# A change to a kernel

A Trainium2 kernel in Tile. Each change is traced through the code before it is run; then its result is given, and at the end why.

## The inputs

From the reference program:

~~~python
kernel_name = 'mk_gps_d4_gnn_r8_b511d7'
~~~

The reference program's inputs, by name, type and shape:

~~~text
x: float32 [512, 768]
src: int32 [8704]
dst: int32 [8704]
edge_attr_256: float32 [8704, 256]
edge_type_3: int32 [8704]
edge_type_4: int32 [8704]
L0_gnn_Wn: float32 [768, 768]
L0_gnn_bn: float32 [768]
L0_gnn_We: float32 [768, 256]
L0_gnn_be: float32 [768]
L0_gnn_W1: float32 [3, 768, 1536]
L0_gnn_b1: float32 [3, 768]
L0_gnn_ln_g: float32 [3, 768]
L0_gnn_ln_b: float32 [3, 768]
L0_gnn_W2: float32 [3, 768, 768]
L0_gnn_b2: float32 [3, 768]
L0_gnn_Wqkv: float32 [2304, 768]
L0_gnn_bqkv: float32 [2304]
L0_gnn_Wo: float32 [768, 768]
L0_gnn_bo: float32 [768]
L0_mix_qkv_w: float32 [2304, 768]
L0_mix_qkv_b: float32 [2304]
L0_mix_proj_w: float32 [768, 768]
L0_mix_proj_b: float32 [768]
L0_mix_rf: float32 [256, 96]
L0_ffn_Ws: float32 [768, 8]
L0_ffn_bs: float32 [8]
L0_ffn_W1: float32 [8, 768, 384]
L0_ffn_b1: float32 [8, 384]
L0_ffn_W2: float32 [8, 384, 768]
L0_ffn_b2: float32 [8, 768]
L1_gnn_W1: float32 [3, 768, 768]
L1_gnn_q1: float32 [768, 4]
L1_gnn_k1: float32 [768, 4]
L1_gnn_b1: float32 [768]
L1_gnn_W2: float32 [3, 768, 768]
L1_gnn_q2: float32 [768, 1]
L1_gnn_k2: float32 [768, 1]
L1_gnn_b2: float32 [768]
L1_mix_W_qkv: float32 [768, 2304]
L1_mix_W_proj: float32 [768, 768]
L1_mix_b_proj: float32 [768]
L1_mix_gamma: float32 [768]
L1_mix_beta: float32 [768]
L1_mix_random_features: float32 [256, 64]
L1_ffn_in_weight: float32 [384, 768]
L1_ffn_in_bias: float32 [384]
L1_ffn_out_weight: float32 [384, 768]
L2_gnn_W1: float32 [4, 768, 768]
L2_gnn_root1: float32 [768, 768]
L2_gnn_b1: float32 [768]
L2_gnn_W2: float32 [4, 768, 768]
L2_gnn_root2: float32 [768, 768]
L2_gnn_b2: float32 [768]
L2_gnn_W3: float32 [4, 768, 768]
L2_gnn_root3: float32 [768, 768]
L2_gnn_b3: float32 [768]
L2_mix_w_qkv: float32 [768, 2304]
L2_mix_w_proj: float32 [768, 768]
L2_mix_b_proj: float32 [768]
L2_ffn_Wg: float32 [768, 8]
L2_ffn_W1: float32 [8, 768, 384]
L2_ffn_b1: float32 [8, 384]
L2_ffn_W2: float32 [8, 384, 768]
L2_ffn_b2: float32 [8, 768]
L3_gnn_W_fc: float32 [64, 64]
L3_gnn_attn_l: float32 [12, 64]
L3_gnn_attn_r: float32 [12, 64]
L3_gnn_W_res: float32 [64, 64]
L3_mix_w_qkv: float32 [768, 2304]
L3_mix_w_proj: float32 [768, 768]
L3_mix_b_proj: float32 [768]
L3_ffn_gate_weight: float32 [16, 768]
L3_ffn_Wg: float32 [16, 3072, 768]
L3_ffn_Wu: float32 [16, 3072, 768]
L3_ffn_Wd: float32 [16, 768, 3072]
L3_ffn_Ws_g: float32 [1536, 768]
L3_ffn_Ws_u: float32 [1536, 768]
L3_ffn_Ws_d: float32 [768, 1536]
~~~

## The kernel

This version passes the check below. Parts that the changes do not touch are left out, as marked.

~~~python
from contextlib import ExitStack
import numpy as np
import concourse.bass as bass
import concourse.tile as tile
from concourse import mybir
from concourse._compat import with_exitstack
from concourse.masks import make_identity
F32 = mybir.dt.float32
BF16 = mybir.dt.bfloat16
I16 = mybir.dt.int16
I32 = mybir.dt.int32
AF = mybir.ActivationFunctionType
OP = mybir.AluOpType
AX = mybir.AxisListType
PSUM = bass.MemoryType.PSUM
DRAM = bass.MemoryType.DRAM
P = 128
N = 512
NT = N // P
D = 768
KC = D // P
HW = 384
NE = 8704
EJ = NE // P
WB = 2304
# ... lines 26 to 50 left out
def _layout(i):
# ... lines 52 to 55 left out
    def col(name, m):
        cols[name] = m
# ... lines 58 to 122 left out
    at, off = {}, 0
    for n, m in cols.items():
        at[n] = (off, m.shape[1])
# ... lines 126 to 128 left out
class Net:
    def __init__(self, ctx, tc, dram, at, out):
        self.tc, self.nc, self.d, self.at, self.out = tc, tc.nc, dram, at, out
        nc = self.nc
        self.cw = ExitStack()
        self.wp = self.cw.enter_context(tc.tile_pool(name="wp", bufs=6, side="right"))
        self.keep = ctx.enter_context(tc.tile_pool(name="keep", bufs=1))
# ... lines 136 to 138 left out
        self.dp = ctx.enter_context(tc.tile_pool(name="dp", bufs=1, space=DRAM))
# ... lines 140 to 152 left out
        self.which = 0
# ... lines 154 to 159 left out
        self.io16 = keep.tile([P, 16], F32, name="io16")
        nc.gpsimd.iota(self.io16, pattern=[[1, 16]], base=0, channel_multiplier=0, allow_small_or_imprecise_dtypes=True)
        self.io8 = self.io16[:, :8]
# ... lines 163 to 167 left out
        with tc.tile_pool(name="init", bufs=1) as ip:
# ... lines 169 to 175 left out
    def ps(self):
        return self.pp.tile([P, 512], F32, tag="ps", name="ps")
    def col(self, name, k=0, n=1, parts=P):
        o, w = self.at[name]
        assert k + n <= w
        return self.cols[:parts, o + k : o + k + n]
# ... lines 182 to 192 left out
    def wk(self, ap):
        return self.w(ap).rearrange("p (k n) -> p k n", k=KC)
    def wr(self, ap, pool=None):
        return self.w(ap, pool).rearrange("p (k n) -> p k n", k=3)
# ... lines 197 to 200 left out
    def bias(self, ap, n=D):
# ... lines 202 to 221 left out
        self.nc.gpsimd.dma_start(t, bass.AP(tensor=ap.tensor, offset=ap.offset, ap=[[0, P], [1, D]]))
        return t
    def fm(self, blocks, xT, done, nbs=None):
        for nb in range(blocks.shape[0]) if nbs is None else nbs:
# ... lines 226 to 230 left out
    def tm(self, blocks, xT, done, bias=None, nbs=None, bias_at=0):
        for nb in range(blocks.shape[0]) if nbs is None else nbs:
# ... lines 233 to 241 left out
    def acc(self, out, pairs):
        for n, (a, b) in enumerate(pairs):
            self.nc.tensor.matmul(out, a, b, start=n == 0, stop=n == len(pairs) - 1)
    def tr(self, out, in_):
        k = in_.shape[0]
        self.nc.tensor.transpose(out, in_, self.ident[:k, :k])
# ... lines 248 to 253 left out
    def to_tm(self, xT, done):
        for t in range(NT):
            for nb in range(2):
                p = self.ps()
                for f in range(3):
                    self.tr(p[:, f * P : (f + 1) * P], xT[:, nb * 3 + f, t * P : (t + 1) * P])
# ... lines 260 to 262 left out
    def norm(self, x, out):
# ... lines 264 to 271 left out
        nc.scalar.activation(rs, mv[:, :, 1], AF.Sqrt, bias=self.eps)
        nc.vector.reciprocal(rs, rs)
        for t in range(NT):
            nc.vector.tensor_scalar(out[:, t, :], x[:, t, :], mv[:, t, 0:1], rs[:, t : t + 1], OP.subtract, OP.mult)
    def add_x(self, t, nb, p):
        xs = self.x[:, t, nb * HW : (nb + 1) * HW]
        self.nc.vector.tensor_add(xs, xs, p)
    def counts(self, c0, g0):
        nc, tc, d = self.nc, self.tc, self.d
        self.T16 = self.dp.tile([NT, P, N], I16, name="T16")
        self.R16 = self.dp.tile([NT, P, 3, N], I16, name="R16")
        self.S32 = self.dp.tile([NT, P, 4, N], F32, name="S32")
        AT = g0.tile([P, NT, N], F32, name="AT")
        with ExitStack() as c:
# ... lines 286 to 291 left out
            raw = sp.tile([P, 4, EJ], I32, name="so")
# ... lines 293 to 296 left out
            add = one.tile([P, EJ], F32, name="add")
            for n, ((e, u), (f, v)) in enumerate((((3, 0), (3, 1)), ((3, 2), (3, 3)), ((2, 0), (2, 1)))):
                nc.vector.tensor_scalar(worth[:, n, :], ind[:, f, :], float(v), BASE, OP.is_equal, OP.mult)
                nc.vector.tensor_scalar(add, ind[:, e, :], float(u), None, OP.is_equal)
                nc.vector.tensor_add(worth[:, n, :], worth[:, n, :], add)
# ... lines 302 to 323 left out
            def finish(h, t, n, a1, b1, a0, b0):
# ... lines 325 to 327 left out
                if n < 2:
                    S = made["S"]
                    nc.vector.tensor_add(S[:, 2 * n, :], a1, a0)
                    nc.vector.scalar_tensor_tensor(S[:, 2 * n + 1, :], b1, 2 * OFF, b0, OP.add, OP.add)
                    return
                S = made["S"]
                R = res.tile([P, 3, N], I16, name="R")
# ... lines 335 to 339 left out
                nc.vector.scalar_tensor_tensor(b1, b1, 2 * OFF, b0, OP.add, OP.add)
                nc.scalar.copy(R[:, 1, :], b1)
                nc.vector.tensor_sub(a1, A, a1)
                nc.vector.tensor_sub(R[:, 2, :], a1, b1)
# ... lines 344 to 349 left out
            for h in range(2):
                digit = {}
                for g in range(2):
# ... lines 353 to 355 left out
                    for j in range(g * HJ, (g + 1) * HJ):
# ... lines 357 to 359 left out
                        for n in range(3):
                            nc.vector.tensor_scalar(so[:, n, :], io[:, h * 256 : (h + 1) * 256], ind[:, 0, j : j + 1],
                                                    worth[:, n, j : j + 1], OP.is_equal, OP.mult)
# ... lines 363 to 365 left out
                    for (t, n), p in acc.items():
# ... lines 367 to 369 left out
                        nc.scalar.activation(part, s, AF.Identity, scale=1.0 / BASE, bias=self.shift)
# ... lines 371 to 375 left out
                        nc.vector.tensor_scalar(hi, part, MAGIC, -MAGIC, OP.add, OP.add)
                        nc.vector.scalar_tensor_tensor(lo, hi, -BASE, s, OP.mult, OP.add)
# ... lines 378 to 381 left out
        after = c0.enter_context(tc.tile_pool(name="g0_t", bufs=1))
        deg = after.tile([P, N], F32, name="deg")
        EFT = after.tile([P, 2, N], F32, name="EFT")
        tmp = after.tile([P, P], F32, name="tmp")
# ... lines 386 to 396 left out
        for f in range(KC):
            p = self.ps()
            self.acc(p, [(we[:, k, f * P : (f + 1) * P], EFT[:, k, :]) for k in range(2)])
            nc.vector.scalar_tensor_tensor(EFP[:, f, :], deg, self.col("g0_be", f), p, OP.mult, OP.add)
        return AT, EFP
    def mix0(self, xnT):
# ... lines 403 to 405 left out
        with ExitStack() as outer, ExitStack() as c:
            attn = outer.enter_context(tc.tile_pool(name="m0_attn", bufs=1)).tile([P, NT, D], F32, name="attn")
            one = c.enter_context(tc.tile_pool(name="m0_one", bufs=1))
            two = c.enter_context(tc.tile_pool(name="m0_two", bufs=2))
# ... lines 410 to 419 left out
            self.tm(d["m0_wqkv"], xs, put_v, self.bias(d["m0_bv"]), nbs=(4, 5), bias_at=2 * D)
            for g in range(2):
                qk = one.tile([97, 2, 4, N], F32, name="qk")
                for s, b in ((0, "m0_bq"), (1, "m0_bk")):
                    w = self.wk(d["m0_wqkv"][2 * s + g, 0])
                    sq = []
                    for h in range(4):
# ... lines 427 to 429 left out
                        nc.vector.tensor_scalar(q, p[:96], self.col(b, g * 4 + h, 1, 96), scale, OP.add, OP.mult)
# ... lines 431 to 437 left out
                for h in range(4):
                    hh = g * 4 + h
                    fk = two.tile([P, NT, 256], F32, name="fk")
                    for u in range(2):
                        p = self.ps()
                        for t in range(2):
                            at = slice((2 * u + t) * P, (2 * u + t + 1) * P)
                            self.acc(p[:, t * 256 : (t + 1) * 256], [(qk[:, 1, h, at], rf)])
# ... lines 446 to 457 left out
                    for m in range(2):
                        self.tr(p[:, m * 97 : (m + 1) * 97], kvT[:, m * P : (m + 1) * P])
# ... lines 460 to 468 left out
                    nc.vector.tensor_mul(attn[:, :, hh * 96 : (hh + 1) * 96], p[:, :, :96],
                                         r.to_broadcast([P, NT, 96]))
            c.close()
            self.project(outer, attn, "m0")
    def project(self, c, attn, m, done=None):
        aT = c.enter_context(self.tc.tile_pool(name=m + "_aT", bufs=1)).tile([P, KC, N], F32, name="aT")
        self.to_fm(attn, aT)
        self.tm(self.d[m + "_wp"], self.chunks(aT), done or self.add_x, self.bias(self.d[m + "_bp"]))
    def gnn0(self, nodesT, xnT, AT, EFP):
        nc, tc, d = self.nc, self.tc, self.d
        with ExitStack() as c:
# ... lines 480 to 483 left out
            self.fm(d["g0_wn"], self.chunks(xnT),
                    lambda f, p: nc.vector.tensor_scalar(nodesT[:, f, :], p, self.col("g0_bn", f), None, OP.add))
            self.to_tm(nodesT, put_nodes)
            with tc.tile_pool(name="g0_l", bufs=1) as lp:
                for l in range(3):
                    aggT = lp.tile([P, KC, N], F32, name="aggT")
                    h = lp.tile([P, NT, D], F32, name="h")
                    hT = lp.tile([P, KC, N], F32, name="hT")
# ... lines 492 to 495 left out
                    self.tm(d["g0_w1"][l], self.chunks(nodesT) + self.chunks(aggT),
                            lambda t, nb, p: self.copy(h[:, t, nb * HW : (nb + 1) * HW], p),
                            self.bias(d["g0_b1"][l : l + 1]))
                    self.norm(h, h)
                    for f in range(KC):
                        p = self.ps()
                        for t in range(NT):
                            self.tr(p[:, t * P : (t + 1) * P], h[:, t, f * P : (f + 1) * P])
                        nc.scalar.activation(hT[:, f, :], p, AF.Relu, bias=self.col("g0_lb", l * KC + f),
                                             scale=self.col("g0_lg", l * KC + f))
                    self.fm(d["g0_w2"][l], self.chunks(hT),
                            lambda f, p: nc.vector.scalar_tensor_tensor(
                                nodesT[:, f, :], p, self.col("g0_b2", l * KC + f), nodesT[:, f, :], OP.add, OP.add))
                    self.to_tm(nodesT, put_nodes)
            nc.gpsimd.tensor_add(self.x, self.x, nodes)
    def attention0(self, nodesT):
        nc, tc, d = self.nc, self.tc, self.d
        ns = self.chunks(nodesT)
        with ExitStack() as c:
            att = c.enter_context(tc.tile_pool(name="g0_att", bufs=1))
            two = c.enter_context(tc.tile_pool(name="g0_two", bufs=2))
            v = att.tile([P, NT, D], F32, name="v")
            aT = att.tile([96, 8, N], F32, name="aT")
            self.tm(d["g0_wqkv"], ns, lambda t, nb, p: self.copy(v[:, t, (nb - 4) * HW : (nb - 3) * HW], p),
                    self.bias(d["g0_bv"]), nbs=(4, 5), bias_at=2 * D)
            for g in range(2):
                qk = att.tile([96, 2, 4, N], F32, name="qk")
                for s, b, scale in ((0, "g0_bq", 96 ** -0.5), (1, "g0_bk", 1.0)):
                    w = self.wk(d["g0_wqkv"][2 * s + g, 0])
                    for h in range(4):
                        p = self.ps()
                        self.acc(p[:96], [(w[:, k, h * 96 : (h + 1) * 96], ns[k]) for k in range(KC)])
                        nc.vector.tensor_scalar(qk[:, s, h, :], p[:96], self.col(b, g * 4 + h, 1, 96), scale,
                                                OP.add, OP.mult)
                for h in range(4):
                    pr = two.tile([P, NT, N], F32, name="pr")
                    prT = two.tile([P, NT, N], F32, name="prT")
                    st = self.small.tile([P, NT, 2], F32, name="sm")
                    for t in range(NT):
# ... lines 535 to 538 left out
                        nc.scalar.activation(pr[:, t, :], p, AF.Exp, bias=m, accum_out=s)
                        nc.vector.reciprocal(s, s)
                        nc.vector.tensor_scalar(pr[:, t, :], pr[:, t, :], s, None, OP.mult)
                    for m in range(NT):
                        p = self.ps()
                        for t in range(NT):
                            self.tr(p[:, t * P : (t + 1) * P], pr[:, t, m * P : (m + 1) * P])
                        self.copy(prT[:, m, :], p)
                    hh = g * 4 + h
                    p = self.ps()
                    self.acc(p[:96], [(v[:, m, hh * 96 : (hh + 1) * 96], prT[:, m, :]) for m in range(NT)])
                    self.copy(aT[:, hh, :], p[:96])
            bo = self.bias(d["g0_bo"])
            for nb in range(2):
                ws = [self.w(d["g0_wo"][nb, g])[:96, : 4 * HW].rearrange("p (h n) -> p h n", h=4) for g in range(2)]
                for t in range(NT):
                    p = self.ps()
                    self.acc(p[:, :HW], [(aT[:, h, t * P : (t + 1) * P], ws[h // 4][:, h % 4, :]) for h in range(8)]
                             + [(self.spread(0), bo[:, nb * HW : (nb + 1) * HW])])
# ... lines 558 to 564 stand in the diff
            xn = one.tile([P, NT, D], F32, name="xn")
# ... lines 566 to 573 stand in the diff
            p = self.ps()
            self.acc(p[:E], [(wg[:, k, :], xs[k]) for k in range(KC)])
            loT = one.tile([E, N], F32, name="loT")
            if bs is None:
                nc.vector.tensor_copy(loT, p[:E])
            else:
                nc.vector.tensor_scalar(loT, p[:E], self.col(bs, 0, 1, E), None, OP.add)
            p = self.ps()
            for t in range(NT):
                self.tr(p[:, t * E : (t + 1) * E], loT[:, t * P : (t + 1) * P])
            lo = one.tile([P, NT, E], F32, name="lo")
            nc.vector.tensor_copy(lo, p[:, : NT * E].rearrange("p (t e) -> p t e", t=NT))
            m = one.tile([P, NT, 1], F32, name="m")
            nc.vector.tensor_reduce(m, lo, AX.X, OP.max)
            mb = m.to_broadcast([P, NT, E])
            g = one.tile([P, NT, E], F32, name="g")
            nc.vector.tensor_tensor(g, lo, mb, OP.is_equal)
            nc.vector.scalar_tensor_tensor(g, g, -100.0, self.io8[:, None, :].to_broadcast([P, NT, E]), OP.mult, OP.add)
            least = one.tile([P, NT, 1], F32, name="least")
            nc.vector.tensor_reduce(least, g, AX.X, OP.min)
            nc.vector.tensor_tensor(g, g, least.to_broadcast([P, NT, E]), OP.is_equal)
            gb = one.tile([P, NT, E], BF16, name="gb")
            nc.vector.tensor_copy(gb, g)
            p = self.ps()
            gf = gb.rearrange("p t e -> p (t e)")
            self.acc(p[:, :32], [(self.lower, gf)])
            self.acc(p[:, 32:64], [(self.onesb, gf)])
            cum = one.tile([P, NT + 1, E], F32, name="cum")
            nc.vector.memset(cum[:, 0, :], 0.0)
            for t in range(NT):
# ... lines 604 to 633 stand in the diff
            for t in range(NT):
                nc.vector.tensor_scalar(spot[:, t, :], io, place[:, t, :], None, OP.is_equal)
            p = self.ps()
            for i in range(NB):
                self.acc(p[:, 2 * i : 2 * i + 2], [(spot[:, t, i * P : (i + 1) * P], self.number[:, t, :]) for t in range(NT)])
            sums = one.tile([P, NB], F32, name="sums")
# ... lines 640 to 661 stand in the diff
            nc.scalar.activation(ex, ex, AF.Exp)
            pr = one.tile([P, NT, 1], F32, name="pr")
            nc.vector.tensor_reduce(pr, ex, AX.X, OP.add)
            nc.vector.reciprocal(pr, pr)
            nc.vector.tensor_mul(g, g, pr.to_broadcast([P, NT, E]))
            gT = one.tile([8, N], F32, name="gT")
            p = self.ps()
# ... lines 669 to 693 stand in the diff
                    for j in range(3):
                        self.tr(p[:, j * P : (j + 1) * P], xb[:, (k + j) * P : (k + j + 1) * P])
# ... lines 696 to 702 stand in the diff
                hT = two.tile([P, 3, P], F32, name="hT")
                p = self.ps()
# ... lines 705 to 734 stand in the diff
        with self.tc.tile_pool(name="mk", bufs=2) as mp:
            for s in range(NT):
                for r in range(R):
                    has = mp.tile([P, N], F32, name="has")
                    nc.vector.tensor_scalar(has, C[:, s, r, :], 1.0, None, OP.min)
                    p = self.ps()
                    for t in range(NT):
                        self.tr(p[:, t * P : (t + 1) * P], has[:, t * P : (t + 1) * P])
                    nc.vector.tensor_scalar(mask[:, :, r, s * P : (s + 1) * P],
                                            p.rearrange("p (t s) -> p t s", t=NT), BIG, -BIG, OP.mult, OP.add)
        return mask
    def edge_softmax(self, c, qk, qk3, C, mask, R, H, name):
        nc = self.nc
        one = c.enter_context(self.tc.tile_pool(name=name + "_es1", bufs=1))
        two = c.enter_context(self.tc.tile_pool(name=name + "_es2", bufs=2))
# ... lines 750 to 753 left out
        rows = one.tile([96, N], BF16, name="rows")
        mid = one.tile([2 * R * H, N], BF16, name="mid")
        nc.gpsimd.memset(rows, 0.0)
        for r in range(R):
            for h in range(H):
                b = self.ps()
                self.acc(b, [(self.spread(H + h), qk3[:, r, :])])
                for t in range(NT):
                    nc.vector.tensor_tensor_reduce(junk, b, mask[:, t, r, :], 1.0, -3e38, OP.add, OP.max,
                                                   top[:, t, r, h : h + 1])
        low = one.tile([P, NT, R, H], F32, name="low")
        nc.vector.tensor_add(top, top, q)
        nc.vector.tensor_scalar(low, top, 0.2, None, OP.mult)
        nc.vector.tensor_max(top, top, low)
# ... lines 768 to 774 left out
        nc.vector.scalar_tensor_tensor(m, m, -BIG / 100, m, OP.is_gt, OP.mult)
        k2 = one.tile([P, NT, R, H], F32, name="k2")
        nc.vector.tensor_scalar(k2, k, 0.2, None, OP.mult)
        qm = one.tile([P, NT, 2, R, H], F32, name="qm")
        for r in range(R):
            nc.vector.tensor_sub(qm[:, :, 0, r, :], q[:, :, r, :], m)
            nc.vector.scalar_tensor_tensor(qm[:, :, 1, r, :], q[:, :, r, :], 0.2, m, OP.mult, OP.subtract)
        n = 2 * R * H
        p = self.ps()
        for t in range(NT):
            self.tr(p[:n, t * P : (t + 1) * P], qm[:, t].rearrange("p a r h -> p (a r h)"))
        rest = two.tile([P, N], F32, name="e0")
        self.parts(rows, p[:n], rest[:n], mid, self.copies, nc.vector.tensor_sub)
        def head(h):
            out = []
            for r in range(R):
                b = []
                for a in range(2):
                    j = (a * R + r) * H + h
                    b.append(self.ps())
                    self.acc(b[a], [(self.spread(j), rows)])
                ws = []
                for s in range(NT):
# ... lines 798 to 801 left out
                    nc.scalar.activation(e0, b[0], AF.Exp, bias=k[:, s, r, h : h + 1])
                    nc.scalar.activation(e1, b[1], AF.Exp, bias=k2[:, s, r, h : h + 1])
                    nc.vector.tensor_max(e0, e0, e1)
                    nc.vector.scalar_tensor_tensor(w, e0, 1.0, C[:, s, r, :], OP.min, OP.mult)
# ... lines 806 to 808 left out
    def mix1(self, xn, xnT):
        nc, tc, d = self.nc, self.tc, self.d
        xs = self.chunks(xnT)
        with ExitStack() as c:
            one = c.enter_context(tc.tile_pool(name="m1_one", bufs=1))
            two = c.enter_context(tc.tile_pool(name="m1_two", bufs=2))
# ... lines 815 to 825 left out
            for g in range(2):
# ... lines 827 to 835 left out
                for h in range(6):
                    hh, o = g * 6 + h, h % 2
                    fk = two.tile([P, NT, 256], F32, name="fk")
                    for u in range(2):
                        p = self.ps()
                        for t in range(2):
                            at = slice((2 * u + t) * P, (2 * u + t + 1) * P)
                            self.acc(p[:, t * 256 : (t + 1) * 256], [(ext[:, 1, h, at], rf[:, o, :])])
# ... lines 844 to 861 left out
                    nc.vector.tensor_scalar(r, p[:, :, 64:65], 256e-6, None, OP.add)
                    nc.vector.reciprocal(r, r)
                    nc.vector.tensor_mul(attn[:, :, hh * 64 : (hh + 1) * 64], p[:, :, :64],
                                         r.to_broadcast([P, NT, 64]))
# ... lines 866 to 868 left out
            def put_y(t, nb, p):
                at = slice(nb * HW, (nb + 1) * HW)
                nc.vector.tensor_add(y[:, t, at], xn[:, t, at], p)
# ... lines 872 to 877 left out
    def rgat(self, xT, C, mask, l, H, done):
        nc, tc, d = self.nc, self.tc, self.d
        F = D // H
        with ExitStack() as c:
# ... lines 882 to 887 left out
            wq = self.col(f"g1_qk{l}", 0, KC * 2 * H).rearrange("p (k h) -> p k h", k=KC)
            with tc.tile_pool(name=f"g1_{l}x", bufs=1) as xp:
                for r in range(3):
# ... lines 891 to 904 left out
                    for t in range(NT):
                        self.tr(p[:, t * 2 * H : (t + 1) * 2 * H], qkT[:, t * P : (t + 1) * P])
# ... lines 907 to 910 left out
            for h in range(H):
                w = head(h)
                pairs = [(r, s) for r in range(3) for s in range(NT)]
                for t in range(NT):
                    at = slice(t * P, (t + 1) * P)
                    z = self.small.tile([P, 1], F32, name="z")
                    parts = [(0, F + 1)] if H > 1 else [(HW, D + 1), (0, HW)]
                    for n, (a, b) in enumerate(parts):
                        p = self.ps()
                        self.acc(p[:, : b - a], [(w[r][s][:, at], xr[:, r, s, h, a:b]) for r, s in pairs])
                        if n == 0:
                            nc.vector.tensor_scalar(z, p[:, b - a - 1 : b - a], 1e-16, None, OP.add)
                            nc.vector.reciprocal(z, z)
                        done(t, h * F + a, p[:, : min(b, F) - a], z)
    def gnn1(self, xnT):
        nc, tc, d = self.nc, self.tc, self.d
        with ExitStack() as c:
# ... lines 928 to 933 left out
            b1 = self.bcast(one, d["g1_b1"], "bias")
            def put(t, o, p, z):
                at = slice(o, o + p.shape[1])
                nc.vector.scalar_tensor_tensor(h[:, t, at], p, z, b1[:, at], OP.mult, OP.add)
            self.rgat(xnT, C, mask, 1, 4, put)
            hT = c.enter_context(tc.tile_pool(name="g1_hT", bufs=1)).tile([P, KC, N], F32, name="hT")
            with tc.tile_pool(name="g1_ex", bufs=2) as xp:
                for t in range(NT):
# ... lines 942 to 944 left out
                    nc.vector.tensor_scalar(ex, ex, -1.0, None, OP.add)
                    nc.vector.scalar_tensor_tensor(h[:, t, :], h[:, t, :], 0.0, ex, OP.max, OP.add)
                self.to_fm(h, hT)
            b2 = self.bcast(one, d["g1_b2"], "bias")
            for t in range(NT):
                nc.gpsimd.tensor_add(self.x[:, t, :], self.x[:, t, :], b2)
            def put2(t, o, p, z):
                xs = self.x[:, t, o : o + p.shape[1]]
                nc.vector.scalar_tensor_tensor(xs, p, z, xs, OP.mult, OP.add)
            self.rgat(hT, C, mask, 2, 1, put2)
    def ffn1(self):
        nc, tc, d = self.nc, self.tc, self.d
        with tc.tile_pool(name="f1", bufs=1) as one:
            xn = one.tile([P, NT, D], F32, name="xn")
            xnT = one.tile([P, KC, N], F32, name="xnT")
            self.norm(self.x, xn)
            self.to_fm(xn, xnT)
            w1, w2 = self.wk(d["f1_w1"]), self.wr(d["f1_w2"])
            hT = one.tile([P, 3, N], F32, name="hT")
            for f in range(3):
                p = self.ps()
                self.acc(p, [(w1[:, k, f * P : (f + 1) * P], xnT[:, k, :]) for k in range(KC)])
                nc.scalar.activation(hT[:, f, :], p, AF.Gelu, bias=self.col("f1_b1", f))
            for t in range(NT):
                for nb in range(2):
                    p = self.ps()
                    self.acc(p[:, :HW], [(hT[:, k, t * P : (t + 1) * P], w2[:, k, nb * HW : (nb + 1) * HW])
                                         for k in range(3)])
                    self.add_x(t, nb, p[:, :HW])
    def mix2(self, xnT):
        nc, tc, d = self.nc, self.tc, self.d
        xs = self.chunks(xnT)
        with ExitStack() as c:
            one = c.enter_context(tc.tile_pool(name="m2_one", bufs=1))
            two = c.enter_context(tc.tile_pool(name="m2_two", bufs=3))
# ... lines 980 to 984 left out
            def elu1(out, p):
# ... lines 986 to 989 left out
                nc.vector.scalar_tensor_tensor(out, p, 0.0, e[:, :n], OP.max, OP.add)
# ... lines 991 to 996 left out
            for f in range(KC):
                p = self.ps()
                self.acc(p[:, : P + 1], [(k[:, t, f * P : (f + 1) * P], v[:, t, f, :]) for t in range(NT)])
                for a in range(2):
                    rows = slice(64 * a, 64 * a + 64)
                    self.copy(kv[rows, f, rows], p[rows, rows])
                    self.copy(kv[rows, f, P + a : P + a + 1], p[rows, P : P + 1])
            for t in range(NT):
                for f in range(KC):
# ... lines 1006 to 1009 left out
                    nc.vector.tensor_mul(attn[:, t, f * P : (f + 1) * P].rearrange("p (a d) -> p a d", a=2),
                                         p[:, :P].rearrange("p (a d) -> p a d", a=2), z.to_broadcast([P, 2, 64]))
            self.project(c, attn, "m2")
    def gnn2(self, xn, xnT):
        nc, tc, d = self.nc, self.tc, self.d
        with ExitStack() as c:
            one = c.enter_context(tc.tile_pool(name="g2_one", bufs=1))
            two = c.enter_context(tc.tile_pool(name="g2_two", bufs=2))
# ... lines 1018 to 1026 left out
            h, hT = xn, xnT
            for l in range(3):
                outs = [self.ps() for _ in range(KC)]
                def product(blocks, xT, first, last):
                    for nb in range(2):
                        w = self.wk(blocks[nb, 0])
# ... lines 1033 to 1044 left out
                held = gather(0)
                for r in range(4):
                    after = gather(r + 1) if r < 3 else None
                    product(d[f"g2_w{l + 1}"][r], held, False, r == 3)
                    held = after
                new = two.tile([P, KC, N], F32, name="new")
                for f in range(KC):
                    nc.scalar.activation(new[:, f, :], outs[f], AF.Relu if l < 2 else AF.Identity,
                                         bias=self.col(f"g2_b{l + 1}", f))
                hT = new
# ... lines 1055 to 1058 left out
    def mix3(self, xnT):
        nc, tc, d = self.nc, self.tc, self.d
        xs = self.chunks(xnT)
        with ExitStack() as c:
            one = c.enter_context(tc.tile_pool(name="m3_one", bufs=1))
            two = c.enter_context(tc.tile_pool(name="m3_two", bufs=2))
# ... lines 1065 to 1095 left out
    def gnn3(self, xnT):
        nc, tc, d = self.nc, self.tc, self.d
        H, E = 12, 64
        with ExitStack() as c:
            one = c.enter_context(tc.tile_pool(name="g3_one", bufs=1))
            two = c.enter_context(tc.tile_pool(name="g3_two", bufs=2))
# ... lines 1102 to 1126 left out
            for n, a in enumerate(("g3_ar", "g3_al")):
                at = self.bcast(two, d[a], "at").rearrange("p (h e) -> p h e", h=H)
                for t in range(NT):
                    pr = two.tile([P, H, E], F32, name="pr")
# ... lines 1131 to 1154 left out
            held = head(0)[0]
            for h in range(H):
                after = head(h + 1)[0] if h + 1 < H else None
                gather(h, held)
                held = after
            for t in range(NT):
                nc.vector.scalar_tensor_tensor(self.x[:, t, :], res[:, t, :], 0.0, self.x[:, t, :], OP.max, OP.add)
    def ffn3(self):
        nc, tc, d = self.nc, self.tc, self.d
        NX, CAP = 16, 64
        with ExitStack() as c:
            one = c.enter_context(tc.tile_pool(name="f3_one", bufs=1))
            two = c.enter_context(tc.tile_pool(name="f3_two", bufs=2))
            sp = c.enter_context(tc.tile_pool(name="f3_s", bufs=6))
            self.cw.close()
            self.wp = c.enter_context(tc.tile_pool(name="f3_w", bufs=10, side="right"))
            xn = one.tile([P, NT, D], F32, name="xn")
# ... lines 1172 to 1185 left out
            before = one.tile([P, NT, N], BF16, name="before")
            for t in range(NT):
                nc.vector.tensor_scalar(before[:, t, :], io, me[:, t : t + 1], None, OP.is_lt)
            above = one.tile([P, NT, NX], F32, name="above")
# ... lines 1190 to 1215 left out
            def way(q):
# ... lines 1217 to 1225 left out
            def back(q, t):
# ... lines 1227 to 1268 left out
            def down(q, n, h, wd, po):
# ... lines 1270 to 1272 left out
                hT = two.tile([P, HW], F32, name="hT")
# ... lines 1274 to 1313 left out
            held = up(*steps[0], up_w(*steps[0]))
            for i, (q, n) in enumerate(steps):
# ... lines 1316 to 1321 left out
                after = up(*steps[i + 1], ws) if i + 1 < len(steps) else None
                down(q, n, held, wd, po)
                held = after
# ... lines 1325 to 1333 left out
def tile_net(ctx, tc, dram, at, out, only=ALL):
    net = Net(ctx, tc, dram, at, out)
    nc = tc.nc
    def normed(pool):
        xn = pool.tile([P, NT, D], F32, name="xn")
# ... lines 1339 to 1342 left out
    with ExitStack() as ck, ExitStack() as c0:
# ... lines 1344 to 1347 left out
        with tc.tile_pool(name="L0", bufs=1) as pool:
            xnT = pool.tile([P, KC, N], F32, name="xnT")
            with tc.tile_pool(name="L0n", bufs=1) as p2:
                xn = p2.tile([P, NT, D], F32, name="xn")
# ... lines 1352 to 1362 left out
    with tc.tile_pool(name="L1", bufs=1) as pool:
        xnT = pool.tile([P, KC, N], F32, name="xnT")
        with tc.tile_pool(name="L1n", bufs=1) as p2:
            xn = p2.tile([P, NT, D], F32, name="xn")
# ... lines 1367 to 1374 left out
    with tc.tile_pool(name="L2", bufs=1) as pool:
        xn, xnT = normed(pool)
# ... lines 1377 to 1382 left out
    with tc.tile_pool(name="L3", bufs=1) as pool:
        xnT = pool.tile([P, KC, N], F32, name="xnT")
        with tc.tile_pool(name="L3n", bufs=1) as p2:
            xn = p2.tile([P, NT, D], F32, name="xn")
# ... lines 1387 to 1397 left out
def build(arrays, at, only=ALL):
# ... lines 1399 to 1408 left out
def kernel(**inputs):
    from concourse.bass_utils import run_bass_kernel_spmd as _run
    arrays, at = _layout({k: np.asarray(v) for k, v in inputs.items()})
# ... lines 1412 to 1414 left out
~~~

## The check

Each version is built for the chip and then run in the instruction-level simulator with its race detector on. The run must end, and the outputs must be finite and agree with the reference within bounds. A version can fail by a data race, a semaphore race, a deadlock, NaN or inf, wrong values, a read of memory that it has not written, or a refusal by the build. The simulator fills memory that was never written with NaN and refuses most reads of bytes that still belong to an earlier tile. Tile gives a tile its slot at its first write; tiles of one tag take their slots in the order in which the code first writes them, while other ready work may be reordered; a deadlock over slots is found when the kernel is built. The race detector takes semaphore waits and drains, with what follows from them, as order. Queue order serves between TensorE's matmuls and transposes, except in the row-tile case below; on another engine it does not order a compute instruction's write after an earlier compute instruction's read, whatever the distance. It also counts as data races, when nothing orders them, two engines on one PSUM bank and 32-partition quadrant, reads included; two matmuls from different row tiles of one tiling mode into one bank and quadrant; and two Pool instructions in which different Q7 cores both read or both write the same 16 partitions, the cores being counted from each operand's start partition. A wait on an engine's compute instruction covers its earlier compute instructions. Most reads of SBUF or PSUM bytes last written under another tensor's name are refused, padding included.

## Change 1, to the kernel above

~~~diff
--- before.py
+++ after.py
@@ -558,7 +558,7 @@
                     self.add_x(t, nb, p[:, :HW])
     def moe(self, f, act, bs=None):
         nc, tc, d = self.nc, self.tc, self.d
-        E, NM, NB = 8, 3, 8 + 3
+        E, NA, NB = 8, 9, NT + 7
         with ExitStack() as c:
             one = c.enter_context(tc.tile_pool(name=f + "_one", bufs=1))
             two = c.enter_context(tc.tile_pool(name=f + "_two", bufs=2))
@@ -566,8 +566,9 @@
             xnT = one.tile([P, KC, N], F32, name="xnT")
             self.norm(self.x, xn)
             there = self.dp.tile([N, D], F32, name=f + "_there")
-            back = self.dp.tile([NB * P, D], F32, name=f + "_back")
+            back = self.dp.tile([(NB - 1) * P, D], F32, name=f + "_back")
             nc.scalar.dma_start(there.rearrange("(t p) d -> p t d", p=P), xn)
+            nc.scalar.dma_start(back[(NA - 1) * P :].rearrange("(t p) d -> p t d", p=P), xn[:, : NB - NA, :])
             self.to_fm(xn, xnT)
             xs = self.chunks(xnT)
             wg = self.col(f + "_wg", 0, KC * E).rearrange("p (k e) -> p k e", k=KC)
@@ -604,30 +605,30 @@
                 nc.vector.tensor_add(cum[:, t + 1, :], cum[:, t, :], p[:, 32 + t * E : 32 + (t + 1) * E])
             n = cum[:, NT, :]
             bl = one.tile([P, E], F32, name="bl")
-            nc.vector.tensor_scalar(bl, n, float(P), None, OP.is_gt)
-            for k in range(2, NT):
+            nc.vector.tensor_scalar(bl, n, 0.0, None, OP.is_gt)
+            for k in range(1, NT):
                 nc.vector.scalar_tensor_tensor(bl, n, float(k * P), bl, OP.is_gt, OP.add)
             end = one.tile([P, E], F32, name="end")
             nc.vector.tensor_tensor_scan(end, self.ones[:, :E], bl, 0.0, OP.mult, OP.add)
-            more = one.tile([P, 1], I32, name="more")
-            nc.vector.tensor_copy(more, end[:, E - 1 : E])
             beg = one.tile([P, E], F32, name="beg")
             nc.vector.tensor_sub(beg, end, bl)
             at = one.tile([P, NT, E], F32, name="at")
             nc.vector.tensor_add(at, cum[:, :NT, :], p[:, :32].rearrange("p (t e) -> p t e", t=NT))
-            far = one.tile([P, E], F32, name="far")
-            nc.vector.tensor_scalar(far, beg, float(E - 1), None, OP.add)
-            nc.vector.tensor_sub(far, far, self.io8)
-            nc.vector.tensor_scalar(far, far, float(P), None, OP.mult)
-            over = one.tile([P, NT, E], F32, name="over")
-            nc.vector.scalar_tensor_tensor(over, at, float(P), far[:, None, :].to_broadcast([P, NT, E]), OP.is_ge, OP.mult)
-            nc.vector.scalar_tensor_tensor(at, self.io8[:, None, :].to_broadcast([P, NT, E]), float(P), at, OP.mult, OP.add)
-            nc.vector.tensor_add(at, at, over)
+            nc.vector.scalar_tensor_tensor(at, beg[:, None, :].to_broadcast([P, NT, E]), float(P), at, OP.mult, OP.add)
             nc.vector.tensor_mul(at, at, g)
             place = one.tile([P, NT, 1], F32, name="place")
             nc.vector.tensor_reduce(place, at, AX.X, OP.add)
+            front = one.tile([P, NT, 1], F32, name="front")
+            nc.vector.tensor_scalar(front, place, float((NA - 1) * P), None, OP.is_lt)
+            behind = one.tile([P, NT, 1], F32, name="behind")
+            nc.vector.tensor_scalar(behind, place, float(NA * P), None, OP.is_ge)
+            left = one.tile([P, NT, 1], F32, name="left")
+            nc.vector.tensor_add(left, front, behind)
+            nc.vector.scalar_tensor_tensor(behind, behind, -float(P), place, OP.mult, OP.add)
             slot = one.tile([P, NT], I32, name="slot")
-            nc.vector.tensor_copy(slot, place[:, :, 0])
+            nc.vector.tensor_mul(slot, behind[:, :, 0], left[:, :, 0])
+            more = one.tile([P, 1], I32, name="more")
+            nc.vector.tensor_copy(more, end[:, E - 1 : E])
             spot = one.tile([P, NT, NB * P], BF16, name="spot")
             io = one.tile([P, NB * P], I16, name="io")
             nc.gpsimd.iota(io, pattern=[[1, NB * P]], base=0, channel_multiplier=0)
@@ -640,22 +641,22 @@
             nc.vector.tensor_reduce(sums, p[:, : 2 * NB].rearrange("p (i a) -> p i a", a=2), AX.X, OP.add)
             who = one.tile([P, NB], I32, name="who")
             nc.vector.tensor_copy(who, sums)
-            own = one.tile([P, NM, E], F32, name="own")
-            low = one.tile([P, NM, E], F32, name="low")
-            iob = self.io16[:, :NM, None].to_broadcast([P, NM, E])
-            nc.vector.tensor_tensor(own, iob, end[:, None, :].to_broadcast([P, NM, E]), OP.is_lt)
-            nc.vector.tensor_tensor(low, iob, beg[:, None, :].to_broadcast([P, NM, E]), OP.is_ge)
+            own = one.tile([P, NB, E], F32, name="own")
+            low = one.tile([P, NB, E], F32, name="low")
+            iob = self.io16[:, :NB, None].to_broadcast([P, NB, E])
+            nc.vector.tensor_tensor(own, iob, end[:, None, :].to_broadcast([P, NB, E]), OP.is_lt)
+            nc.vector.tensor_tensor(low, iob, beg[:, None, :].to_broadcast([P, NB, E]), OP.is_ge)
             nc.vector.tensor_mul(own, own, low)
-            nc.vector.tensor_mul(low, own, self.io8[:, None, :].to_broadcast([P, NM, E]))
-            which = one.tile([P, NM, 1], F32, name="which")
+            nc.vector.tensor_mul(low, own, self.io8[:, None, :].to_broadcast([P, NB, E]))
+            which = one.tile([P, NB, 1], F32, name="which")
             nc.vector.tensor_reduce(which, low, AX.X, OP.add)
-            rows = one.tile([P, NM], I32, name="rows")
+            rows = one.tile([P, NB], I32, name="rows")
             nc.vector.tensor_scalar(rows, which[:, :, 0], float(P), self.me, OP.mult, OP.add)
-            b1 = one.tile([P, NM, 3, E], F32, name="b1")
-            nc.vector.tensor_mul(b1, own[:, :, None, :].to_broadcast([P, NM, 3, E]),
+            b1 = one.tile([P, NB, 3, E], F32, name="b1")
+            nc.vector.tensor_mul(b1, own[:, :, None, :].to_broadcast([P, NB, 3, E]),
                                  self.col(f + "_b1", 0, 3 * E).rearrange("p (e k) -> p k e", e=E)[:, None, :, :]
-                                 .to_broadcast([P, NM, 3, E]))
-            bias = one.tile([P, NM, 3, 1], F32, name="bias")
+                                 .to_broadcast([P, NB, 3, E]))
+            bias = one.tile([P, NB, 3, 1], F32, name="bias")
             nc.vector.tensor_reduce(bias, b1, AX.X, OP.add)
             ex = one.tile([P, NT, E], F32, name="ex")
             nc.vector.tensor_sub(ex, lo, mb)
@@ -669,25 +670,30 @@
             for t in range(NT):
                 self.tr(p[:8, t * P : (t + 1) * P], g[:, t, :])
             nc.vector.tensor_copy(gT, p[:8])
+            wayT = one.tile([P, N], F32, name="wayT")
+            p = self.ps()
+            for t in range(NT):
+                way = two.tile([P, P], F32, name="way")
+                nc.vector.tensor_scalar(way, spot[:, t, (NA - 1) * P : NA * P], pr[:, t, :], None, OP.mult)
+                self.tr(p[:, t * P : (t + 1) * P], way)
+            nc.vector.tensor_copy(wayT, p)
+            nc.vector.tensor_mul(left, left, pr)
             b2 = self.row(d[f + "_b2"], parts=8)
             def second_bias(t, nb):
                 p = self.ps()
                 self.acc(p[:, :HW], [(gT[:, t * P : (t + 1) * P], b2[:, nb * HW : (nb + 1) * HW])])
                 self.add_x(t, nb, p[:, :HW])
             def pick(table, i):
-                t = self.wp.tile([P, WB], F32, tag="w", name="w")
+                t = self.wp.tile([P, WB], F32, tag="w", name="w") if i < NA else two.tile([P, WB], F32, name="wm")
                 nc.gpsimd.indirect_dma_start(out=t, out_offset=None, in_=table.rearrange("e p n -> (e p) n"),
-                                             in_offset=bass.IndirectOffsetOnAxis(ap=rows[:, i - E : i - E + 1], axis=0))
+                                             in_offset=bass.IndirectOffsetOnAxis(ap=rows[:, i : i + 1], axis=0))
                 return t
             def first(i):
                 xb = two.tile([P, D], F32, name="xb", bufs=3)
                 nc.gpsimd.indirect_dma_start(out=xb, out_offset=None, in_=there,
                                              in_offset=bass.IndirectOffsetOnAxis(ap=who[:, i : i + 1], axis=0))
-                if i < E:
-                    w1, w2 = self.wk(d[f + "_w1"][i]), self.wr(d[f + "_w2"][i])
-                else:
-                    w1 = pick(d[f + "_w1"], i).rearrange("p (k n) -> p k n", k=KC)
-                    w2 = pick(d[f + "_w2"], i).rearrange("p (k n) -> p k n", k=3)
+                w1 = pick(d[f + "_w1"], i).rearrange("p (k n) -> p k n", k=KC)
+                w2 = pick(d[f + "_w2"], i).rearrange("p (k n) -> p k n", k=3)
                 xbT = two.tile([P, KC, P], F32, name="xbT")
                 for k in range(0, KC, 3):
                     p = self.ps()
@@ -696,7 +702,7 @@
                     self.copy(xbT[:, k : k + 3, :], p[:, :HW].rearrange("p (k n) -> p k n", k=3))
                 p = self.ps()
                 self.acc(p[:, :HW], [(xbT[:, k, :], w1[:, k, :]) for k in range(KC)])
-                h = two.tile([P, HW], F32, name="h")
+                h = two.tile([P, HW], F32, name="h" if i < NA else "hm")
                 self.copy(h, p[:, :HW])
                 return h, w2
             def second(i, h, w2):
@@ -705,30 +711,38 @@
                 for k in range(3):
                     self.tr(p[:, k * P : (k + 1) * P], h[:, k * P : (k + 1) * P])
                 for k in range(3):
-                    b = self.col(f + "_b1", 3 * i + k) if i < E else bias[:, i - E, k, :]
-                    nc.scalar.activation(hT[:, k, :], p[:, k * P : (k + 1) * P], act, bias=b)
+                    nc.scalar.activation(hT[:, k, :], p[:, k * P : (k + 1) * P], act, bias=bias[:, i, k, :])
                 y = two.tile([P, D], F32, name="y")
                 for nb in range(2):
                     p = self.ps()
                     at = slice(nb * HW, (nb + 1) * HW)
                     self.acc(p[:, :HW], [(hT[:, k, :], w2[:, k, at]) for k in range(3)])
                     self.copy(y[:, at], p[:, :HW])
-                nc.scalar.dma_start(back[i * P : (i + 1) * P, :], y)
-            count = nc.values_load(more[:1], min_val=0, max_val=NM)
+                if i != NA - 1:
+                    o = i * P if i < NA else (i - 1) * P
+                    nc.scalar.dma_start(back[o : o + P, :], y)
+                return y
+            count = nc.values_load(more[:1], min_val=4, max_val=NB)
             held = first(0)
-            for i in range(E):
-                after = first(i + 1) if i + 1 < E else None
+            for i in range(NA - 1):
+                after = first(i + 1)
                 second_bias(i // 2, i % 2)
                 second(i, *held)
                 held = after
-            with tc.If(count > 0):
-                for i in range(E, NB):
+            with tc.If(count > NA):
+                for i in range(NA, NB):
                     second(i, *first(i))
             for t in range(NT):
-                y = two.tile([P, D], F32, name="yb")
+                y = two.tile([P, D], F32, name="yb", bufs=NT)
                 nc.gpsimd.indirect_dma_start(out=y, out_offset=None, in_=back,
                                              in_offset=bass.IndirectOffsetOnAxis(ap=slot[:, t : t + 1], axis=0))
-                nc.vector.scalar_tensor_tensor(self.x[:, t, :], y, pr[:, t, :], self.x[:, t, :], OP.mult, OP.add)
+                nc.vector.scalar_tensor_tensor(self.x[:, t, :], y, left[:, t, :], self.x[:, t, :], OP.mult, OP.add)
+            y = second(NA - 1, *held)
+            for t in range(NT):
+                for nb in range(2):
+                    p = self.ps()
+                    self.acc(p[:, :HW], [(wayT[:, t * P : (t + 1) * P], y[:, nb * HW : (nb + 1) * HW])])
+                    self.add_x(t, nb, p[:, :HW])
     def no_edge(self, pool, C, R):
         nc = self.nc
         mask = pool.tile([P, NT, R, N], BF16, name="mask")
~~~

### Trace

**Step 1. The hunks in order.**
- Constants: NM is dropped, NA = 9 enters, and NB = NT + 7 = 11 as before.
- `back` shrinks to 10·128 = 1280 rows. A scalar-queue DMA fills rows 1024..1279 from `xn[:, :2, :]`.
- `bl` now counts every block per expert. `far` and `over` go, `at` becomes beg·128 + position, and `more` moves.
- New tiles `front`, `behind`, `left`. `slot` is formed from them.
- `own`, `low`, `which`, `rows`, `b1`, `bias` widen from 3 to 11.
- New `wayT` (one) and `way` (two), one more PSUM tile, and `left *= pr`.
- `pick` serves all blocks. Tags `wm` and `hm` serve blocks 9 and 10.
- `second` always uses `bias[:, i, k, :]`, skips the store of block 8, shifts 9 and 10 down a block, and returns `y`.
- Main loop: blocks 0..8 are prepared and 0..7 finished. Blocks 9 and 10 sit under `tc.If(count > NA)`. Then come the gathers with four `yb` slots, then block 8 by matmul.

**Step 2. Can 11 blocks hold every token?** `bl` = (n>0)+(n>128)+(n>256)+(n>384), which is ceil(n/128) for n ≤ 512. Over 8 experts and 512 tokens the sum is at most floor((512 + 8·127)/128) = floor(11.9) = 11, and at least 4. `min_val=4, max_val=NB` therefore bounds the value. `io16` has 16 columns, so `self.io16[:, :NB, None]` is inside.

**Step 3. Placement.** `at` first receives `cum[:, :NT, :]` plus the `lower` product. The removed code compared it with `is_ge` against 128, so the position is zero-based. Next, `scalar_tensor_tensor(at, beg..., float(P), at, OP.mult, OP.add)` gives beg·128 + position. Example: expert 0 with 130 tokens and expert 1 with 5 give beg 0 and 2. Token 129 of expert 0 lands at 129 (block 1), and expert 1's first token at 256 (block 2). `own` for block 1 is (1<2)·(1≥0) for expert 0, and for block 2 it picks expert 1. Placement and block owner agree. `g` is still the plain one-hot at `tensor_mul(at, at, g)`, since its product with `pr` comes later.

**Step 4. Does `slot` stay in range?** The trips by place:
- place 500: front 1, behind 0, left 1. `behind` becomes 500, slot 500.
- place 1030 (block 8): front 0, behind 0, left 0, so slot 0.
- place 1160 (block 9): behind 1, left 1. `behind` becomes 1032, slot 1032.
- place 1407: slot 1279, the last row of `back`.

`left` is formed before `behind` is overwritten. The writes land at `o = (i - 1) * P`: block 9 at 1024, block 10 at 1152, so row 1032 is block 9's slot 8, as needed. The int32 output receives exact integers below 2^24.

**Step 5. Could a gather meet an unwritten row?** Rows 0..1023 are written by blocks 0..7 on every path, and rows 1024..1279 by the prefill. The destination view is [128, 2, 768] and the source `xn[:, :2, :]` has the same shape, written by `self.norm`. A slot above 1023 needs place ≥ 1152, thus count ≥ 10, exactly when `count > NA` holds. Block 8 tokens read row 0, which is finite, and are weighted by `left` = 0. The prefill and the stores under the If overlap in `back`. Both are tracked accesses to one pool tile, so Tile supplies the DMA completion wait.

**Step 6. What do unused blocks compute?** For i ≥ `end[7]`, `own` is all zero, so `rows` = `me` (expert 0) and `bias` = 0. `sums` is 0, so `who` = 0. These are legal indices and give finite `y`. The highest row is 7·128+127 = 1023 of the 1024 in `(e p) n`. Each row holds 2304 values for w1 (6·384) and for w2 (3·768), matching WB.

**Step 7. The matmul return path.** `way` = `spot[:, t, 1024:1152]` times `pr[:, t, :]`, [token, slot] in F32. `pr` is already reciprocated. Its transpose fills `p[:, t*P:(t+1)*P]`, so `wayT` is [slot, token]. `acc(p[:, :HW], [(wayT[:, tile t], y[:, half])])` contracts over slots, K = 128, output 384 columns in one bank. A block 8 token gets pr·y here and zero from the gather; any other token has a zero column here. Idle slots of `y` are finite, so zero times them stays zero. The four transposes share a bank but accumulate nothing. `tensor_copy(wayT, p)` has one PSUM input and an fp32 SBUF output. All partitions of both are written.

**Step 8. Order of `left` and `pr`.** `nc.vector.tensor_mul(left, left, pr)` follows the reciprocal and the `slot` product. The two [P, NT, 1] shapes match. The combine loop reads `left` afterwards.

**Step 9. Bias coverage.** `second_bias(i // 2, i % 2)` runs for i = 0..7, so every (t, nb) pair occurs once. Its weights come from `gT`, unchanged.

**Step 10. Slot deadlock across the If?** The held block 8 keeps `h` and `w2`. With two `h` slots, an `h` tag shared with blocks 9 and 10 would make block 10 wait on block 8's slot, which `second(NA - 1, *held)` frees only after the If. Is the tag taken from the name? `rest = two.tile([P, N], F32, name="e0")` and `raw = sp.tile(..., name="so")` suggest that the name is what serves, and the new names are `hm` and `wm`. Under that reading, nothing in the If takes an `h` or `w` slot. `wm`: w1(9), w2(9), then w1(10) takes the first slot after `first(9)`, and w2(10) the second after `second(9)`, both earlier in the code. `xb`, `xbT`, `hT` and `y` from earlier blocks have all their readers before the If or within it.

**Step 11. Main loop slots.** The first trip holds w(0) and w(1), four of six. In a middle trip, first(4) needs two slots freed by earlier blocks; block 1 finished two trips back. The last trip, first(8), likewise needs two slots freed by earlier blocks. Four `yb` gathers have four slots. PSUM tiles are each consumed before long, and none is held over the If.

**Step 12. Scheduling of `x`.** The combine and `add_x` both update `self.x` on VectorE, tracked by tile. The matmuls after `second(8)` depend on its `y` copies, also tracked. GpSimd touches no PSUM in the new code: its gathers land in SBUF tiles.

**Step 13. Space.** `wm` adds 18432 bytes, `yb` 6144, `hm` 3072, `wayT` 2048, `way` 1024, and widened tables about 1.3 KiB. In all this is near 32 KB. Printed moe tiles come to roughly 49 KB in `one` and 62 KB in `two`; with `wp` at 55296 and `x` at 12288, the sum is about 179 KB. The Trainium skill's SBUF page leaves about 208 KiB (212992 bytes). `cols`, masks and row pools are in left-out lines, so the total cannot be formed. Some 34 KB remains for them. `gnn0`, with `nodesT`, `aggT`, `h`, `hT`, `AT` and more, is of comparable size.

**Step 14. Weighing.** No printed line yields a fault. The riskiest new access is the pair `h`/`w2` of block 8 held over the If; the tag names `hm` and `wm` close it. Next is the gather from the shortened `back`, closed by the slot arithmetic of step 4. What remains is SBUF space and unseen helpers. The forecast is that the version should build, finish and agree with the reference.

Verdict before the run: it passes the check (chance of passing: 86 in 100).

### Result

The version passed the check. It also gave the right result on a Trainium2 chip.

## Why change 1 passed

A near version deadlocked:

~~~text
DeadlockException: Deadlock detected!
Tile w_5931 (needed by I-5926, BassTileConditionalBlock from kernel.py::738) is waiting for a slot of tag 'w' (without tag= or offset=, a tile's tag is its name) of pool 'wp' (bufs=6); only 1 of that tag's slots is held (by w_5878), but this control-flow block can't start until as many are free as its body uses.
If the tiles on a line above must be live at the same time, raise bufs= for their tag or give some of them another tag.
  line 1432, in kernel: nc, maps = build(arrays, at)
  line 1426, in build: with tile.TileContext(nc) as tc:
~~~

From that version to this one (the hunks that bear on the fault; 8 others are left out):

~~~diff
--- before.py
+++ after.py
@@ -687,7 +685,7 @@
                 self.add_x(t, nb, p[:, :HW])
             def pick(table, i):
-                t = self.wp.tile([P, WB], F32, tag="w", name="w")
+                t = self.wp.tile([P, WB], F32, tag="w", name="w") if i < NA else two.tile([P, WB], F32, name="wm")
                 nc.gpsimd.indirect_dma_start(out=t, out_offset=None, in_=table.rearrange("e p n -> (e p) n"),
-                                             in_offset=bass.IndirectOffsetOnAxis(ap=rows[:, i - E : i - E + 1], axis=0))
+                                             in_offset=bass.IndirectOffsetOnAxis(ap=rows[:, i : i + 1], axis=0))
                 return t
             def first(i):
@@ -708,5 +703,5 @@
                 p = self.ps()
                 self.acc(p[:, :HW], [(xbT[:, k, :], w1[:, k, :]) for k in range(KC)])
-                h = two.tile([P, HW], F32, name="h")
+                h = two.tile([P, HW], F32, name="h" if i < NA else "hm")
                 self.copy(h, p[:, :HW])
                 return h, w2
@@ -725,17 +719,17 @@
                     self.acc(p[:, :HW], [(hT[:, k, :], w2[:, k, at]) for k in range(3)])
                     self.copy(y[:, at], p[:, :HW])
-                if i != E - 1:
-                    nc.scalar.dma_start(back[i * P : (i + 1) * P, :], y)
+                if i != NA - 1:
+                    o = i * P if i < NA else (i - 1) * P
+                    nc.scalar.dma_start(back[o : o + P, :], y)
                 return y
-            count = nc.values_load(more[:1], min_val=0, max_val=NM)
+            count = nc.values_load(more[:1], min_val=4, max_val=NB)
             held = first(0)
-            for i in range(E - 1):
+            for i in range(NA - 1):
                 after = first(i + 1)
-                for j in range(i, NT * 2 if i == E - 2 else i + 1):
-                    second_bias(j // 2, j % 2)
+                second_bias(i // 2, i % 2)
                 second(i, *held)
                 held = after
-            with tc.If(count > 0):
-                for i in range(E, NB):
+            with tc.If(count > NA):
+                for i in range(NA, NB):
                     second(i, *first(i))
             for t in range(NT):
~~~

The easiest place to break is block 8, whose `h` and `w2` stay live across `with tc.If(count > NA)` until `y = second(NA - 1, *held)`. The deciding rule comes from the message: a control-flow block "can't start until as many are free as its body uses".

The near version held block 7 across its If in the same way. Its body ran `range(E, NB)`, blocks 8 to 10, and each called `pick` twice with `tag="w"`. That is six tiles, all of `bufs=6`. One slot was held by `w_5878`, likely the `w2` of block 7, and its reader stood after the If. Five slots were free where six were needed, and the held one could be freed only after the If.

Here `if i < NA else two.tile([P, WB], F32, name="wm")` moves the body's weights out of `w`. The body takes four `wm` tiles in two slots, none held at entry. `name="h" if i < NA else "hm"` does the same for `h`. There two tiles would meet one free slot; no printed run shows that failure.

The rest holds by arithmetic. At most 11 blocks arise. Place 1152 maps to row 1024 of `back`, where block 9 is stored, and block 8 tokens have `left` 0 and return through `wayT`.

The trace in hindsight. The forecast was right, and step 10 decided it by checking which tags the body shares with the held block.

Step 10 is false in one point: a shared `h` tag "would make block 10 wait on block 8's slot". By the message's rule the whole conditional block, block 9 included, could not start, since its two `h` tiles need two free slots and one is held.

Step 10 took the name-as-tag rule from other names; the message states it outright. The pass settles the space total left open in step 13, which rested on left-out lines, and the unseen helpers mentioned in step 14. The recounts hold: 11 blocks and row 1279. The trace named no second fault.

To carry over. When a change keeps a tile live across a `tc.If` and reads it afterwards, count for each tag the slots the body uses against those free at entry, because the conditional block waits for them before it starts.
